# A change to a kernel

A Trainium2 kernel in Tile for eight cores. Each change is traced through the code before it is run; then its result is given, and at the end why.

## The inputs

From the reference program:

~~~python
kernel_name = 'mk_xattn_seq_d2_seqx_r4_44d6f7'
~~~

The reference program's inputs, by name, type and shape, before any split over the cores:

~~~text
x: bfloat16 [2, 512, 320]
ctx_768: bfloat16 [2, 1024, 192]
L0_xattn_Wq: bfloat16 [320, 320]
L0_xattn_Wk: bfloat16 [192, 320]
L0_xattn_Wv: bfloat16 [192, 320]
L0_xattn_Wq_ca: bfloat16 [4, 320]
L0_xattn_Wk_ca: bfloat16 [192, 320]
L0_xattn_Wv_ca: bfloat16 [192, 320]
L0_xattn_Wout: bfloat16 [320, 320]
L0_xattn_b_out: bfloat16 [320]
L1_xattn_n1_g: bfloat16 [320]
L1_xattn_n1_b: bfloat16 [320]
L1_xattn_q1: bfloat16 [320, 320]
L1_xattn_k1: bfloat16 [320, 320]
L1_xattn_v1: bfloat16 [320, 320]
L1_xattn_o1_w: bfloat16 [320, 320]
L1_xattn_o1_b: bfloat16 [320]
L1_xattn_n2_g: bfloat16 [320]
L1_xattn_n2_b: bfloat16 [320]
L1_xattn_q2: bfloat16 [320, 320]
L1_xattn_k2: bfloat16 [192, 320]
L1_xattn_v2: bfloat16 [192, 320]
L1_xattn_o2_w: bfloat16 [320, 320]
L1_xattn_o2_b: bfloat16 [320]
L1_xattn_n3_g: bfloat16 [320]
L1_xattn_n3_b: bfloat16 [320]
L1_xattn_ff_w1: bfloat16 [320, 2560]
L1_xattn_ff_b1: bfloat16 [2560]
L1_xattn_ff_w2: bfloat16 [1280, 320]
L1_xattn_ff_b2: bfloat16 [320]
~~~

## The kernel

This version passes the check below. Parts that the changes do not touch are left out, as marked.

~~~python
import numpy as np
import ml_dtypes
from concourse import bass, mybir
from concourse.kernels.custom_comms.operand import DstId, remote_transfer
from concourse.libnrt import (
    PhysicalAddress,
    get_dma_mask_from_physical,
    logical_to_physical_core_id,
)
BF = mybir.dt.bfloat16
F32 = mybir.dt.float32
ACT = mybir.ActivationFunctionType
ALU = mybir.AluOpType
POOL = mybir.EngineType.Pool
EPS = 1e-5
CW = 51
def input_shard_spec():
    return {}
def _phys(node4):
    return [logical_to_physical_core_id(lg, node4, trn_type="TRN2") for lg in range(128)]
def _bf(a):
    return np.ascontiguousarray(np.asarray(a, np.float32).astype(ml_dtypes.bfloat16))
def _ap(base, *dims):
    return bass.AP(base.tensor, base.offset, [base.ap[0], *[list(d) for d in dims]])
def kernel(tc, ins, outs):
    nc = tc.nc
    out = outs[0]
    V, A, PE, G, SP = nc.vector, nc.scalar, nc.tensor, nc.gpsimd, nc.sync
    I = {k: v for k, v in ins.items()}
# ... lines 30 to 58 left out
    with tc.sbuf_pool(name="yp", bufs=1) as yp, ExitStack() as st:
        wp = st.enter_context(tc.sbuf_pool(name="wp", bufs=1))
        kp = st.enter_context(tc.sbuf_pool(name="kp", bufs=2))
        pp = st.enter_context(tc.sbuf_pool(name="pp", bufs=4))
        psO = st.enter_context(tc.psum_pool(name="psO", bufs=2))
# ... lines 64 to 66 left out
        def wt(name, shape, dt=BF):
            return wp.tile(shape, dt, name=name)
# ... lines 69 to 76 left out
        A.dma_start(out=ident[:], in_=c_id[:, :])
# ... lines 78 to 89 left out
        A.dma_start(out=wqca[:, :, 0:40], in_=W0("Wq_ca")[:].rearrange("p (h d) -> p h d", h=8))
        def slc(name, src, p, k):
            t = wt(name, [p, k, 80])
            A.dma_start(out=t[:], in_=src[:, bass.ds(aquad * 80, 80)].rearrange("(c p) n -> p c n", p=p))
            return t
# ... lines 95 to 104 left out
        def ld192(eng, name, src, pad=0):
            t = wt(name, [96, 2, 320 + pad])
            eng.dma_start(out=t[:, :, 0:320], in_=src[:].rearrange("(c p) n -> p c n", p=96))
            return t
        def ld320(eng, name, src, n=320, pad=0):
            t = wt(name, [128, 3, n + pad])
            eng.dma_start(out=t[:, 0:2, 0:n], in_=src[0:256, :].rearrange("(c p) n -> p c n", p=128))
            eng.dma_start(out=t[0:64, 2, 0:n], in_=src[256:320, :])
            G.memset(t[64:128, 2, :], 0.0)
            return t
        def ldrow(eng, name, src, n=320):
            t = wt(name, [64, n])
            eng.dma_start(out=t[:], in_=src[:].unsqueeze(0).to_broadcast([64, n]))
            return t
# ... lines 119 to 126 left out
        G.tensor_copy(out=mask[:], in_=maskb[:])
# ... lines 128 to 151 left out
        def load_ff(after):
            V.tensor_copy(out=w1[0:1, 0:2, 0:1], in_=after)
            V.tensor_copy(out=w2[0:1, 0:2, 0:1], in_=after)
            SP.dma_start(out=w1[:, 0:2, :], in_=W1("ff_w1")[0:256, :].rearrange("(c p) n -> p c n", p=128))
            G.memset(w1[64:128, 2, :], 0.0)
            SP.dma_start(out=w1[0:64, 2, :], in_=W1("ff_w1")[256:320, :])
            SP.dma_start(out=w1[64:65, 2, :], in_=W1("ff_b1")[:].unsqueeze(0))
            SP.dma_start(out=w2[:], in_=W1("ff_w2")[:].rearrange("(c p) n -> p c n", p=128))
        fb2 = ldrow(SP, "fb2", W1("ff_b2"))
        def dup_tail(w):
            kn = w.shape[1]
            if kn == 2:
                G.tensor_copy(out=w[:, :, 320:384], in_=w[:, :, 256:320])
            else:
                G.tensor_copy(out=w[:, :, 320:384], in_=w[:, :, 256:320])
# ... lines 167 to 169 left out
        G.memset(rall[:], 1.0)
        nhalf = wt("nhalf", [64, 1], F32)
        G.memset(nhalf[:], -0.5)
        v0a = wt("v0a", [128, 8, 2, 41])
        G.memset(v0a[:, :, :, 40:41], 1.0)
# ... lines 175 to 199 left out
        ybuf = yp.tile([128, 8, 324], BF, name="ybuf")
# ... lines 201 to 226 left out
        def flat(t):
            return t.rearrange("p a b -> p (a b)") if len(t.shape) == 3 else t
# ... lines 229 to 243 left out
        def send_kv(h):
            def vdst(r):
                return vall[h][64 * (r % 2) : 64 * (r % 2) + 64, r // 2, :]
            send_group(h, 4, lambda r, d: [(flat(ks[h][:]), kall[h][:, r, :])], [kall[h][:]])
            send_group(8 + h, 4, lambda r, d: [(flat(vs[h][:]), vdst(r))], [vall[h][:]])
        def send_o(h):
            def build(r, d):
                return [(on0[h][64 * (d % 2) : 64 * (d % 2) + 64, d // 2, :], orv[h][:, r * 80 : (r + 1) * 80])]
            send_group(5 + h, 4, build, [orv[h][:]])
        def send_k2():
            def build(r, d):
                return [(flat(k2o[:]), k2r[:, r, :]), (v2o[:].rearrange("p c t d -> p (c t d)"), v2r[:, r, :])]
            send_group(7, 2, build, [k2r[:], v2r[:]])
        def send_y(h):
            for arm in tc.SwitchCoreId([POOL], n=narm):
                r = arm.logical % 8
                [(dst, m)] = peers(arm, [0], 8)
                cc.remote_dma_fused([
                    remote_transfer(dst_ids=[dst], dma_engine_mask=m, remote_sem=cc.sems[2 + h].sem,
                                    src=ypay[h][:], dst=ybuf[64 * h : 64 * h + 64, r, :])
                ])
                if r == 0:
                    cc.wait_inc(cc.sems[2 + h], 64, acquire=[ybuf[:]])
        def M(shape, dt=F32, name="M"):
            return psM.tile(shape, dt, name="M")
        def dup(base, n, step=160, cnt=64):
            return _ap(base, (step, 2), (1, cnt))
        def mm(o, l, r, start, stop, **kw):
            return PE.matmul(o, lhsT=l, rhs=r, start=start, stop=stop, **kw)
        bank = [None]
        def keep(n=1, w=180):
            for _ in range(n):
                mm(bank[0][:, 330 : 330 + w], zer[:, 0:128], zer[:, 0:w], False, False, skip_group_check=True)
        def newO(n=1):
            O = psO.tile([128, 512], F32, name="O")
            for _ in range(n):
                mm(O[:, :], zer[:, 0:128], zer[:], True, False, skip_group_check=True)
            bank[0] = O
            return O
        nl = [0]
        def rcp(src, p):
            n = int(np.prod(src.shape[1:]))
            r = rall[0:p, nl[0] : nl[0] + n]
            nl[0] += n
            if len(src.shape) == 3:
                r = r.rearrange("p (a b) -> p a b", a=src.shape[1])
            V.reciprocal(out=r, in_=src)
            return r
        KC = ((0, 128), (1, 128), (2, 64))
        pe = tc.manual_schedule(engines={mybir.EngineType.PE})
        st.enter_context(pe)
        class Pipe:
            def __init__(self):
                self.q = []
                self.auto = True
            def add(self, scores, outputs):
                P = scores()
                self.q.append(lambda: outputs(P))
            def pop(self):
                self.q.pop(0)()
            def push(self, scores, outputs):
                self.add(scores, outputs)
                if self.auto and len(self.q) > 2:
                    self.pop()
            def flush(self):
                while self.q:
                    self.q.pop(0)()
        pipe = Pipe()
        Oca = newO(9)
        xbT = wt("xbT", [128, 4, 512])
        for c in range(4):
            o, i = xa[:, c, :, 0:40], xb[:, c].rearrange("p (h d) -> p h d", h=8)
            V.tensor_copy(out=o, in_=i)
        xps = [psS.tile([128, 2, 512], F32, name="S")[:, 0].bitcast(BF).rearrange("p (t n) -> p t n", t=2) for _ in range(2)]
        for c in range(4):
            for t in range(4):
                PE.transpose(xps[t // 2][:, t % 2, c * 128 : (c + 1) * 128],
                             xa[:, c, 2 * t : 2 * t + 2, :].rearrange("p h d -> p (h d)"), ident[:])
        V.tensor_copy(out=xbT[:, 0:2, :], in_=xps[0])
        A.copy(out=xbT[:, 2:4, :], in_=xps[1])
        ps = M([128, 4, CW])
        for t in range(4):
            mm(ps[:, t, :], wqca[:, 2 * t : 2 * t + 2, :].rearrange("p h d -> p (h d)"), cat[:], True, True)
        qc = wt("qc", [128, 4, CW])
        V.tensor_copy(out=qc[:], in_=ps[:])
        for _ in range(4):
            mm(Oca[:, :], zer[:, 0:128], zer[:], True, False, skip_group_check=True)
        V.tensor_copy(out=wqp[0:40, :, :, 0:40], in_=wqs[0:40].rearrange("p c (h d) -> p c h d", h=2))
        V.tensor_copy(out=wqp[64:104, :, :, 0:40], in_=wqs[64:104].rearrange("p c (h d) -> p c h d", h=2))
        V.tensor_copy(out=wkp[:, :, :, 0:40], in_=wks[:].rearrange("p c (h d) -> p c h d", h=2))
        ctxT = wt("ctxT", [96, 2, 1024])
        def ctx_tr(hf, ks=(0, 1)):
            for k in ks:
                ps = M([96, 512], BF)
                for c in range(4):
                    PE.transpose(ps[:, c * 128 : (c + 1) * 128], ctx[:, hf * 4 + c, 96 * k : 96 * k + 96], ident[:])
                if k == 0 or hf:
                    V.tensor_copy(out=ctxT[:, k, hf * 512 : hf * 512 + 512], in_=ps[:])
                else:
                    A.copy(out=ctxT[:, k, hf * 512 : hf * 512 + 512], in_=ps[:])
        q0T = wt("q0T", [128, 512])
        def q0proj():
            ps = M([128, 512])
            for t in range(4):
                mm(ps[:], wqp[:, t].rearrange("p h d -> p (h d)"), xbT[:, t, :], t == 0, t == 3)
            V.tensor_copy(out=q0T[:], in_=ps[:])
        k0T = wt("k0T", [128, 1024])
        def k0proj(hf):
            ps = M([128, 512])
            for k in range(2):
                mm(ps[:], wkp[:, k].rearrange("p h d -> p (h d)"), ctxT[:, k, hf * 512 : hf * 512 + 512], k == 0, k == 1)
            (V.tensor_copy if hf else A.copy)(out=k0T[:, hf * 512 : hf * 512 + 512], in_=ps[:])
        def v0proj(hf):
            ps = M([128, 4, 80])
            for c in range(4):
                for k in range(2):
                    mm(ps[:, c, :], ctxT[:, k, (hf * 4 + c) * 128 : (hf * 4 + c + 1) * 128], wvs[:, k, :], k == 0, k == 1)
            V.tensor_copy(out=v0a[:, 4 * hf : 4 * hf + 4, :, 0:40], in_=ps[:].rearrange("p c (h d) -> p c h d", h=2))
        S40 = 40.0**-0.5
        Ocav = Oca[0:CW, 0:328].rearrange("p (h d) -> p h d", h=8)
        def ca_scores(g):
            S = psS.tile([128, 2, 512], F32, name="S")
            for c in range(2):
                for t in range(4):
                    for i in range(2):
                        o = (c * 4 + t) * CW
                        r = slice(64 * i, 64 * i + 64)
                        mm(S[:, i, o : o + CW], xbT[r, t, (2 * g + c) * 128 : (2 * g + c + 1) * 128], qc[r, t, :], True, True)
            P = pp.tile([128, 2, 8 * CW], BF, name="Pc")
            A.activation(P[:], S[:, :, 0 : 8 * CW], ACT.Exp, scale=S40)
            return P
        def ca_out(g, P):
            for c in range(2):
                for hd in range(8):
                    o = (c * 4 + hd // 2) * CW
                    mm(Ocav[:, hd, :], P[:, hd % 2, o : o + CW], xa[:, 2 * g + c, hd, 0:41],
                       False, g == 1 and c == 1, skip_group_check=True)
        def norm_ca(O, name):
            rc = rcp(O[:, :, 40], CW)
            hs = wt(name, [CW, 384])
            V.memset(hs[:, 320:384], 0.0)
            V.tensor_tensor(out=hs[:, 0:320].rearrange("p (h d) -> p h d", h=8), in0=O[:, :, 0:40],
                            in1=rc.unsqueeze(2).to_broadcast([CW, 8, 40]), op=ALU.mult)
            return hs
        ctx_tr(0)
        Pc0 = ca_scores(0)
        q0proj()
        k0proj(0)
        Pc1 = ca_scores(1)
        v0proj(0)
        O0 = [None, None]
        on0 = [wt("on0_%d" % h, [128, 2, 80]) for h in range(2)]
        q0v = q0T[:].rearrange("p (r h q) -> p r h q", r=4, h=2)
        def l0_scores(h, g):
            S = psS.tile([128, 2, 512], F32, name="S")
            for c in range(2):
                for hd in range(2):
                    mm(S[:, hd, c * 256 : (c + 1) * 256], k0T[64 * hd : 64 * hd + 64, (2 * g + c) * 128 : (2 * g + c + 1) * 128],
                       q0v[64 * hd : 64 * hd + 64, :, h, :], True, True)
            P = pp.tile([128, 2, 512], BF, name="P")
            A.activation(P[:], S[:], ACT.Exp, scale=S40)
            return P
        def l0_out(h, g, P):
            if O0[h] is None:
                Oh = newO()
                O0[h] = Oh[:, 0:164].rearrange("p (a b d) -> p a b d", a=2, b=2)
            n = 128 if g < 2 else 127
            for c in range(2):
                for b in range(2):
                    for hd in range(2):
                        mm(O0[h][:, b, hd, :], P[0:n, hd, c * 256 + b * 128 : c * 256 + b * 128 + 128], v0a[0:n, 2 * g + c, hd, :],
                           False, g == 3 and c == 1, skip_group_check=True)
            if g == 3:
                l0_done(h)
        def l0_group(h, g):
            pipe.add(lambda: l0_scores(h, g), lambda P: l0_out(h, g, P))
        def l0_done(h):
            rc = rcp(O0[h][:, :, :, 40], 128)
            V.tensor_tensor(out=on0[h][:].rearrange("p b (h d) -> p b h d", h=2), in0=O0[h][:, :, :, 0:40],
                            in1=rc.unsqueeze(3).to_broadcast([128, 2, 2, 40]), op=ALU.mult)
            send_o(h)
        def tr64(src):
            ps = M([128, 3, 64], BF)
            for c in range(3):
                PE.transpose(ps[:, c, :], src[:, c * 128 : (c + 1) * 128], ident[0:64, 0:64])
            OT = kp.tile([128, 3, 64], BF, name="OT")
            V.tensor_copy(out=OT[:], in_=ps[:])
            return OT
        def o_norm(O, npair, d, h):
            rc = rcp(O[:, :, 2 * d], 128)
            On = Onp[h][:, 0:320].rearrange("p (t i d) -> p t i d", t=npair, i=2)
            for i in range(2):
                sl = slice(64 * i, 64 * i + 64)
                V.tensor_tensor(out=On[:, :, i, :], in0=O[sl, :, i * d : (i + 1) * d],
                                in1=rc[sl].unsqueeze(2).to_broadcast([64, npair, d]), op=ALU.mult)
                yield
        def newX():
            return psO.tile([128, 512], F32, name="O")[0:64, 0:320]
        def o_proj(OT, w, resid, name, h, bnext):
            ps = M([64, 320])
            for c in range(3):
                mm(ps[:], OT[:, c, :], w[:, c, :], c == 0, c == 2)
            x = wt("%s%d" % (name, h), [64, 320], F32)
            V.tensor_tensor(out=x[:], in0=ps[:], in1=resid, op=ALU.add)
            xn = wt("%s%dn" % (name, h), [64, 320], F32)
            return x, xn, bnext
        def resid_next(x, xn, bnext):
            G.tensor_tensor(out=xn[:], in0=x, in1=bnext[:], op=ALU.add)
        def stats(x):
            return moments(bnstats(x))
        def bnstats(x):
            bs = kp.tile([64, 6], F32, name="bs")
            V.bn_stats(out=bs[:], in_=x)
            return bs
        def moments(bs):
            ag = kp.tile([64, 2], F32, name="ag")
            V.bn_aggr(out=ag[:], in_=bs[:])
            rs = kp.tile([64, 1], F32, name="rs")
            ve = kp.tile([64, 1], F32, name="ve")
            V.tensor_scalar(out=ve[:], in0=ag[:, 1:2], scalar1=EPS, scalar2=None, op0=ALU.add)
            G.tensor_tensor(out=rs[:], in0=ve[:], in1=nhalf[:], op=ALU.pow)
            return ag, rs
        def centred(x, ag, rs, h):
            V.tensor_scalar(out=zp[h][:, 0:320], in0=x, scalar1=ag[:, 0:1], scalar2=rs[:], op0=ALU.subtract, op1=ALU.mult)
        def turned(h):
            ps = M([128, 2, 64], BF)
            pb = M([128, 64], BF)
            tp = (ps[:, 0, :], pb[:], ps[:, 1, :])
            for c in range(3):
                PE.transpose(tp[c], zp[h][:, c * 128 : (c + 1) * 128], ident[0:64, 0:64])
            return tp
        def affine(tp, s, h):
            for c in range(3):
                g, b = lnT[:, c, 2 * s : 2 * s + 1], lnT[:, c, 2 * s + 1 : 2 * s + 2]
                o = hT[s][h][c][:, 0:64]
                if c == 1:
                    A.activation(o, tp[c], ACT.Identity, scale=g, bias=b)
                else:
                    V.tensor_scalar(out=o, in0=tp[c], scalar1=g, scalar2=b, op0=ALU.mult, op1=ALU.add)
            if s and (s, h) not in ((2, 1), (1, 0)):
                keep(3)
            return hT[s][h]
        def scaled(x, ag, rs, s, h):
            centred(x, ag, rs, h)
            return affine(turned(h), s, h)
        def lnorm(x, s, h):
            return scaled(x, *stats(x), s, h)
        def qkT(w, hs, ps=None):
            ps = M([128, 3, 64]) if ps is None else ps
            for u in range(3):
                for c in range(3):
                    mm(ps[:, u, :], w[:, c, 128 * u : 128 * u + 128], hs[c][:, 0:64], c == 0, c == 2)
            return ps
        def qbd(ps, act=False, other=None):
            qb = kp.tile([128, 3, 4, 64], BF, name="qb")
            if act:
                for j in range(4):
                    A.activation(qb[:, :, j, :], ps[:], ACT.Identity, scale=mask[:, j : j + 1])
                return qb
            if other is not None:
                V.tensor_tensor(out=qb[:, :, 0:2, :], in0=ps[:].unsqueeze(2).to_broadcast([128, 3, 2, 64]),
                                in1=mask[:, 0:2].unsqueeze(1).unsqueeze(3).to_broadcast([128, 3, 2, 64]), op=ALU.mult)
                for j in (2, 3):
                    A.activation(qb[:, :, j, :], other, ACT.Identity, scale=mask[:, j : j + 1])
                return qb
            qt = kp.tile([128, 3, 64], BF, name="qt")
            V.tensor_copy(out=qt[:], in_=ps[:])
            for j in range(4):
                V.tensor_scalar(out=qb[:, :, j, :], in0=qt[:], scalar1=mask[:, j : j + 1], scalar2=None, op0=ALU.mult)
            return qb
        def l1_main(O, qb, kfn, vfn, fill=True):
            def scores():
                S = psS.tile([128, 2, 512], F32, name="S")
                for u in range(2):
                    for j in range(2):
                        mm(S[:, j, u * 256 : (u + 1) * 256], kfn(64 * j, u),
                           qb()[64 * j : 64 * j + 64, u].rearrange("p s q -> p (s q)"), True, True)
                P = pp.tile([128, 2, 512], BF, name="P")
                A.activation(P[:], S[:], ACT.Exp, scale=0.25)
                return P
            def outputs(P):
                for j in range(2):
                    for u in range(2):
                        for s in range(2):
                            o = u * 256 + s * 128
                            p = 4 * u + 2 * j + s
                            mm(O()[:, p, :], P[:, j, o : o + 128], vfn(p), False, False, skip_group_check=True)
                if fill:
                    keep(2)
            pipe.push(scores, outputs)
        def l1_tail(O, qb, kfns, vfns, last, fill=True):
            n = len(kfns)
            w = 256 * (n // 2)
            def scores():
                S = psS.tile([128, 2, 512], F32, name="S")
                for c in range(n):
                    b = 64 * (c % 2)
                    mm(S[:, c % 2, (c // 2) * 256 : (c // 2) * 256 + 256], kfns[c](b, 2),
                       qb()[b : b + 64, 2].rearrange("p s q -> p (s q)"), True, True)
                P = pp.tile([128, 2, 512], BF, name="P")
                A.activation(P[:, :, 0:w], S[:, :, 0:w], ACT.Exp, scale=0.25)
                return P
            def outputs(P):
                for c in range(n):
                    for s in range(2):
                        o = (c // 2) * 256 + s * 128
                        mm(O()[:, 8 + s, :], P[:, c % 2, o : o + 128], vfns[c](8 + s), False, last and c == n - 1,
                           skip_group_check=True)
                if fill:
                    keep(2)
            pipe.push(scores, outputs)
        tok = [_ap(ctxT[:, k, 4 * 128 + 127 : 4 * 128 + 128], (128, 4)) for k in range(2)]
        def tok_bd():
            t = wt("tokbd", [128, 2, 3, 8, 4])
            ps = M([128, 2, 3, 4])
            for i, w in enumerate((wkca, wvca)):
                for c in range(3):
                    for k in range(2):
                        mm(ps[:, i, c, :], w[:, k, 128 * c : 128 * c + 128], tok[k], k == 0, k == 1)
            for c in range(3):
                mk = mask[:, 6 + 8 * c : 14 + 8 * c].unsqueeze(1).unsqueeze(3).to_broadcast([128, 2, 8, 4])
                V.tensor_tensor(out=t[:, :, c], in0=ps[:, :, c].unsqueeze(2).to_broadcast([128, 2, 8, 4]), in1=mk, op=ALU.mult)
            return t
        X1, QB1 = [None, None], [None, None]
        def chainA(h):
            OT = tr64(orv[h])
            yield
            x1 = newX()
            for c in range(3):
                mm(x1, OT[:, c, :], wout[:, c, :], c == 0, False)
            mm(x1, P2T[:, 64 * h : 64 * h + 64], caU[:, h, :], False, True)
            yield
            bs = bnstats(x1)
            yield
            ar = moments(bs)
            yield
            centred(x1, *ar, h)
            yield
            tp = turned(h)
            yield
            hs = affine(tp, 0, h)
            yield
            pk = qkT(k1, hs)
            V.tensor_copy(out=ks[h][:].rearrange("p q u -> p u q"), in_=pk[:])
            ps = M([128, 320]) if h else psS.tile([128, 2, 512], F32, name="S")[:, 0, 0:320]
            for c in range(3):
                mm(ps, hs[c][:], v1[:, c, :], c == 0, c == 2)
            A.copy(out=vs[h][:, :, 0:32], in_=ps[0:64, :].rearrange("p (t d) -> p t d", t=10))
            send_kv(h)
            yield
            other = None
            if h == 0:
                ps, other = (qkT(q1, hs, psS.tile([128, 2, 512], F32, name="S")[:, 0, 0:192].rearrange("p (u q) -> p u q", u=3))
                             for _ in range(2))
            else:
                ps = qkT(q1, hs)
            yield
            QB1[h] = qbd(ps, other=other)
            yield
            X1[h] = wt("x1n%d" % h, [64, 320], F32)
            V.tensor_tensor(out=X1[h][:], in0=x1, in1=o1b[:], op=ALU.add)
            yield
        def step(g, n=1):
            for _ in range(n):
                next(g, None)
        def k2v2():
            dup_tail(k2)
            ctoT = wt("ctoT", [96, 2, 256])
            ps = psS.tile([128, 2, 512], F32, name="S")[0:96, 0].bitcast(BF)[:, 0:512].rearrange("p (k n) -> p k n", k=2)
            for k in range(2):
                for c in range(2):
                    PE.transpose(ps[:, k, c * 128 : c * 128 + 128], ctxo[:, c, 96 * k : 96 * k + 96], ident[:])
            A.copy(out=ctoT[:], in_=ps)
            yield
            S = psS.tile([128, 2, 512], F32, name="S")
            for u in range(3):
                for k in range(2):
                    mm(S[:, u // 2, (u % 2) * 256 : (u % 2) * 256 + 256], k2[:, k, 128 * u : 128 * u + 128], ctoT[:, k, :],
                       k == 0, k == 1)
            A.copy(out=k2o[:].rearrange("p u n -> p (u n)"), in_=S[:].rearrange("p a b -> p (a b)")[:, 0:768])
            yield
            S = psS.tile([128, 2, 512], F32, name="S")
            for c in range(2):
                for k in range(2):
                    mm(S[:, c, 0:320], ctoT[:, k, c * 128 : (c + 1) * 128], v2[:, k, :], k == 0, k == 1)
            A.copy(out=v2o[:, :, :, 0:32], in_=S[:, :, 0:320].rearrange("p c (t d) -> p c t d", t=10))
            yield
        def dump(n):
            t = psS.tile([128, 2, 512], F32, name="S")[:, 0]
            for _ in range(n):
                mm(t, zer[:, 0:128], zer[:], True, False, skip_group_check=True)
            return t
        def newO1(h):
            O1[h] = newO()[:, 0:330].rearrange("p (t d) -> p t d", t=10)
        cA = [chainA(0), chainA(1)]
        O1 = [None, None]
        dve = st.enter_context(ExitStack())
        dve.enter_context(tc.manual_schedule(engines={mybir.EngineType.DVE}))
        id2 = wt("id2", [128, 64])
        for i in range(2):
            G.tensor_copy(out=id2[64 * i : 64 * i + 64, :], in_=ident[64 * i : 64 * i + 64, 64 * i : 64 * i + 64])
        P2T = wt("P2T", [128, 128])
        G.memset(P2T[:], 0.0)
        G.memset(P2T[32:33, :], 1.0)
        G.tensor_copy(out=P2T[64:128, :].rearrange("p (h q) -> p h q", h=2),
                      in_=ident[64:128, 64:128].unsqueeze(1).to_broadcast([64, 2, 64]))
        lnT = wt("lnT", [128, 3, 6], F32)
        V.memset(lnT[64:128, 2, :], 0.0)
        V.memset(lnT[64:65, 2, 5:6], 1.0)
        dup_tail(k1)
        dup_tail(q1)
        l0_group(0, 0)
        ctx_tr(1)
        l0_group(0, 1)
        ca_out(0, Pc0)
        k0proj(1)
        l0_group(1, 0)
        ca_out(1, Pc1)
        cahs = norm_ca(Ocav, "cahs1")
        pipe.pop()
        l0_group(0, 2)
        v0proj(1)
        bd = tok_bd()
        pipe.pop()
        l0_group(0, 3)
        caT = wt("caT", [128, 3, CW])
        ps = M([128, 3, 64], BF)
        for c in range(3):
            PE.transpose(ps[:, c, 0:CW], cahs[:, c * 128 : c * 128 + 128], ident[0:CW, 0:CW])
        V.tensor_copy(out=caT[:], in_=ps[:, :, 0:CW])
        pipe.pop()
        l0_group(1, 1)
        q2T = wt("q2T", [128, 3, CW])
        ps = M([128, 3, CW])
        for u in range(3):
            for c in range(3):
                mm(ps[:, u, :], wq[:, c, 128 * u : 128 * u + 128], caT[:, c, :], c == 0, c == 2)
        V.tensor_copy(out=q2T[:], in_=ps[:])
        pipe.pop()
        pipe.pop()
        l0_group(1, 2)
        ps = M([CW, 8, 4])
        for c in range(3):
            mm(ps[:].rearrange("p h t -> p (h t)"), q2T[:, c, :], bd[:, 0, c].rearrange("p h t -> p (h t)"), c == 0, c == 2)
        P2 = wt("P2", [CW, 8, 4], F32)
        A.activation(P2[:], ps[:], ACT.Exp, scale=S40)
        P2s = wt("P2s", [CW, 8], F32)
        V.tensor_reduce(out=P2s[:], in_=P2[:], axis=mybir.AxisListType.X, op=ALU.add)
        rc = rcp(P2s[:], CW)
        P2n = wt("P2n", [CW, 32])
        V.tensor_tensor(out=P2n[:].rearrange("p (h t) -> p h t", h=8), in0=P2[:],
                        in1=rc.unsqueeze(2).to_broadcast([CW, 8, 4]), op=ALU.mult)
        ps = M([128, 3, 6], BF)
        for c, n in KC:
            PE.transpose(ps[0:n, c, :], lnv[:, c * 128 : c * 128 + n], ident[0:6, 0:6])
        V.tensor_copy(out=lnT[:, 0:2, :], in_=ps[:, 0:2, :])
        V.tensor_copy(out=lnT[0:64, 2, :], in_=ps[0:64, 2, :])
        l0_group(1, 3)
        pipe.pop()
        kv = k2v2()
        step(kv)
        ps = M([32, 320])
        for c in range(3):
            mm(ps[:], bd[:, 1, c].rearrange("p h t -> p (h t)"), wout[:, c, :], c == 0, c == 2)
        V.tensor_copy(out=caU[0:32, 0, :], in_=ps[:])
        A.copy(out=caU[0:32, 1, :], in_=ps[:])
        pipe.pop()
        pipe.pop()
        step(cA[0])
        ps = M([32, 128])
        mm(ps[:], P2n[:], gt[:], True, True)
        V.tensor_copy(out=P2T[0:32, :], in_=ps[:])
        dump(1)
        step(cA[0], 3)
        step(kv)
        step(cA[1])
        dump(1)
        step(cA[1])
        step(cA[0])
        step(cA[0])
        step(kv)
        step(cA[1])
        step(cA[0])
        step(cA[1])
        step(cA[0])
        step(cA[1])
        step(cA[0])
        step(cA[1], 2)
        step(cA[0])
        step(cA[1])
        step(cA[0])
        def kself(kh, c):
            def f(base, u):
                return _ap(kall[kh][base : base + 64, 2 * c, u : u + 1], (3, 128))
            return f
        def vself(kh, c):
            return lambda p: vall[kh][:, c, p * 33 : (p + 1) * 33]
        def selftail(qh):
            ch = [(kh, c) for kh in range(2) for c in range(2)]
            l1_tail(lambda: O1[qh], lambda: QB1[qh], [kself(*a) for a in ch], [vself(*a) for a in ch], True, False)
        def selfmain(qh, kh, c):
            l1_main(lambda: O1[qh], lambda: QB1[qh], kself(kh, c), vself(kh, c), (qh, kh, c) != (0, 1, 1))
        selfmain(0, 0, 0)
        newO1(0)
        step(cA[1], 3)
        selfmain(0, 0, 1)
        send_k2()
        selfmain(0, 1, 0)
        newO1(1)
        selfmain(0, 1, 1)
        selftail(0)
        def chain(h, O, s, w, resid, bnext, after, fold=None, halves=False):
            for i, _ in enumerate(o_norm(O[h], 10, 16, h)):
                if i or halves:
                    yield
            OT = tr64(Onp[h])
            if fold:
                x = newX()
                mm(x, id2[:], fold()[:], True, False)
            yield
            if fold:
                for c in range(3):
                    mm(x, OT[:, c, :], w[:, c, :], False, c == 2)
                xn = wt("x%d_%dn" % (s, h), [64, 320], F32) if s == 1 else None
            else:
                x, xn, _ = o_proj(OT, w, resid(), "x%d_" % s, h, bnext)
                x = x[:]
            yield
            ar = stats(x)
            yield
            centred(x, *ar, h)
            yield
            tp = turned(h)
            yield
            hs = affine(tp, s, h)
            yield
            after(hs, x if s == 2 and fold else xn)
            yield
            if fold:
                if s == 1:
                    V.tensor_tensor(out=xn[:], in0=x, in1=bnext[:], op=ALU.add)
            else:
                resid_next(x, xn, bnext)
            yield
        def split(name, x):
            t = wt(name, [128, 320])
            V.tensor_copy(out=t[0:64], in_=x)
            V.tensor_tensor(out=t[64:128], in0=x, in1=t[0:64], op=ALU.subtract)
            return t
        def chainB(h):
            def after(hs, xn):
                other = None
                if h == 0:
                    S = psS.tile([128, 2, 512], F32, name="S")[:, 0, 0:192].rearrange("p (u q) -> p u q", u=3)
                    other = qkT(q2, hs, S)
                QB2[h] = qbd(qkT(q2, hs), other=other)
                X2[h] = xn
            return chain(h, O1, 1, o1, lambda: X1[h][:], o2b, after, (lambda: R1) if h == 0 else None, h == 1)
        dup_tail(q2)
        X2, QB2 = [None, None], [None, None]
        cB = [chainB(0), chainB(1)]
        R1 = split("r1", X1[0][:])
        pipe.auto = False
        selfmain(1, 0, 0)
        pipe.pop()
        pipe.pop()
        step(cB[0])
        selfmain(1, 0, 1)
        pipe.pop()
        selfmain(1, 1, 0)
        step(cB[0], 2)
        selfmain(1, 1, 1)
        step(cB[0])
        pipe.pop()
        selftail(1)
        pipe.pop()
        step(cB[0])
        pipe.pop()
        step(cB[0])
        pipe.pop()
        pipe.auto = True
        bank[0] = dump(2)
        step(cB[0])
        step(cB[1], 2)
        step(cB[0])
        def kx(c):
            def f(base, u):
                return k2r[base : base + 64, c // 2, u * 256 + (c % 2) * 128 : u * 256 + (c % 2) * 128 + 128]
            return f
        def vx(c):
            return lambda p: v2r[:, c // 2, (c % 2) * 330 + p * 33 : (c % 2) * 330 + (p + 1) * 33]
        O2 = [None, None]
        def cross(h, g, c):
            if O2[h] is None:
                O2[h] = newO()[:, 0:330].rearrange("p (t d) -> p t d", t=10)
            O, qb = lambda: O2[h], lambda: QB2[h]
            if c < 4:
                l1_main(O, qb, kx(4 * g + c), vx(4 * g + c))
            else:
                cs = range(4 * g, 4 * g + 4)
                l1_tail(O, qb, [kx(c) for c in cs], [vx(c) for c in cs], g == 1, (h, g) != (1, 1))
        X3, H3 = [None, None], [None, None]
        def chainC(h):
            def after(hs, xn):
                H3[h], X3[h] = hs, xn
            return chain(h, O2, 2, o2, lambda: X2[h][:], fb2, after, (lambda: R2) if h == 1 else None)
        def ff(h):
            hs = H3[h]
            S = [[None, None], [None, None]]
            def proj(part, k):
                f = S[part][k] = psF.tile([128, 512], F32, name="f")[:, 0:320]
                for i in range(5):
                    u = 5 * part + i
                    for c in range(3):
                        mm(f[:, i * 64 : (i + 1) * 64], w1[:, c, 1280 * k + u * 128 : 1280 * k + (u + 1) * 128], hs[c][:],
                           c == 0, c == 2)
                return f
            def gelu(part):
                ge = kp.tile([128, 320], BF, name="ge")
                A.activation(ge[:], proj(part, 1), ACT.Gelu)
                return ge
            def gated(part, ge):
                pr = kp.tile([128, 320], BF, name="pr")
                V.tensor_tensor(out=pr[:], in0=S[part][0], in1=ge[:], op=ALU.mult)
                return pr
            ge0 = gelu(0)
            yield
            proj(0, 0)
            yield
            pr0 = gated(0, ge0)
            yield
            ge1 = gelu(1)
            yield
            proj(1, 0)
            yield
            pr1 = gated(1, ge1)
            yield
            y = X3[1] if h else newX()
            for part, pr in enumerate((pr0, pr1)):
                for i in range(5):
                    u = 5 * part + i
                    mm(y, pr[:, i * 64 : (i + 1) * 64], w2[:, u, :], u == 0 and not h, u == 9, skip_group_check=True)
                yield
            V.tensor_tensor(out=ypay[h][:, 0:320], in0=y, in1=fb2[:] if h else X3[h][:], op=ALU.add)
            send_y(h)
        def store(h):
            SP.dma_start(out=out[:].flatten_outer_dims().rearrange("(r a p) f -> a p r f", r=8, a=2)[h],
                         in_=ybuf[64 * h : 64 * h + 64, :, 0:320])
        def check_sums():
            ok = wt("okf", [128, 64], F32)
            cnt = wt("okc", [128, 1])
            V.tensor_scalar(out=ok[:], in0=rall[:], scalar1=1e-30, scalar2=None, op0=ALU.is_gt)
            V.scalar_tensor_tensor(out=ok[:], in0=rall[:], scalar=1e20, in1=ok[:], op0=ALU.is_lt, op1=ALU.mult)
            yield
            with nc.allow_low_precision("counts up to 64 are exact in bf16"):
                V.tensor_reduce(out=cnt[:], in_=ok[:], axis=mybir.AxisListType.X, op=ALU.add)
            yield
            ps = M([64, 1])
            mm(ps[:], ones[:], cnt[:], True, True)
            V.tensor_scalar(out=ypay[0][:, 320:321], in0=ps[:], scalar1=128.0 * 64, scalar2=None, op0=ALU.not_equal)
        cC = [chainC(0), chainC(1)]
        F = [ff(0), ff(1)]
        sB = {0: 1, 1: 2, 2: 1, 5: 2, 6: 1, 7: 1}
        for g in range(2):
            for c in range(5):
                cross(0, g, c)
                step(cB[1], sB.get(5 * g + c, 0))
                if g == 0 and c == 0:
                    step(cB[0])
                    load_ff(QB2[0][0:1, 0:2, 0, 0:1])
        R2 = split("r2", X2[1][:])
        dve.close()
        sC = {1: 1, 2: 1, 3: 2, 4: 1, 7: 2, 8: 1, 9: 1}
        for g in range(2):
            for c in range(5):
                cross(1, g, c)
                step(cC[0], sC.get(5 * g + c, 0))
        pipe.flush()
        scores.close()
        psF = st.enter_context(tc.psum_pool(name="psF", bufs=4))
        check = check_sums()
        dve = st.enter_context(ExitStack())
        dve.enter_context(tc.manual_schedule(engines={mybir.EngineType.DVE}))
        step(cC[1])
        step(F[0], 2)
        step(check)
        step(cC[1])
        step(F[0])
        step(cC[1])
        step(F[0], 2)
        step(cC[1])
        step(check)
        step(F[0], 2)
        step(cC[1])
        step(check)
        step(cC[1])
        step(F[0])
        step(cC[1], 2)
        step(F[0])
        dve.close()
        store(0)
        flag = yp.tile([1, 1], mybir.dt.int32, name="flag")
        fl = yp.tile([1, 8], mybir.dt.float32, name="fl")
        G.tensor_copy(out=fl[:], in_=ybuf[0:1, :, 320:321].rearrange("p r o -> p (r o)"))
        for n in (4, 2, 1):
            G.tensor_tensor(out=fl[:, 0:n], in0=fl[:, 0:n], in1=fl[:, n : 2 * n], op=ALU.add)
        G.tensor_copy(out=flag[:], in_=fl[:, 0:1])
        step(F[1], 12)
        tc.no_sync_barrier()
        bad = nc.values_load(flag[0:1, 0:1])
        cc.wait_inc(cc.sems[4], passed.remote_sem_inc(), acquire=[ybuf[:]])
        st.close()
        with tc.If(bad == 0, preferred_fallthrough_block=False) as fine:
            store(1)
        with fine.Else():
            _guarded(tc, I, out, c_id, c_id320, c_g192)
def _guarded(tc, I, out, c_id, c_id320, c_g192):
    nc = tc.nc
    V, A, PE, G = nc.vector, nc.scalar, nc.tensor, nc.gpsimd
    W0 = lambda n: I["L0_xattn_" + n]
    W1 = lambda n: I["L1_xattn_" + n]
    X = mybir.AxisListType.X
    def chunks(n):
        return [(i, min(128, n - 128 * i)) for i in range((n + 127) // 128)]
    with (
        tc.sbuf_pool(name="gw", bufs=1) as gw,
        tc.sbuf_pool(name="gk", bufs=1) as gk,
        tc.psum_pool(name="gS", bufs=1) as gS,
        tc.psum_pool(name="gM", bufs=2) as gM,
    ):
        def wt(name, shape, dt=BF):
            return gw.tile(shape, dt, name="g_" + name)
        def kt(name, shape, dt=BF):
            return gk.tile(shape, dt, name="g_" + name)
        def M(shape, dt=F32):
            return gM.tile(shape, dt, name="g_M")
        def mm(o, l, r, start, stop):
            PE.matmul(o, lhsT=l, rhs=r, start=start, stop=stop)
        ident = wt("ident", [128, 128])
        A.dma_start(out=ident[:], in_=c_id[:, :])
        def row(name, src):
            t = wt(name, [128, 320])
            A.dma_start(out=t[:], in_=src[:].unsqueeze(0).to_broadcast([128, 320]))
            return t
        def transposed(dst, src, k):
            for c, n in chunks(k):
                for t in range(src.shape[1]):
                    ps = M([128, 128], BF)
                    PE.transpose(ps[0:n, :], src[:, t, c * 128 : c * 128 + n], ident[:])
                    V.tensor_copy(out=dst[0:n, c, t * 128 : (t + 1) * 128], in_=ps[0:n, :])
        def weight(t, src):
            for c, n in chunks(src.shape[0]):
                A.dma_start(out=t[0:n, c, :], in_=src[c * 128 : c * 128 + n, :])
            return t
        def attention(acc, xq, kq, wq, xk, kk, wk, wv, nk, d, wo):
            scale = float(d) ** -0.5
            with tc.For_i(0, 320, d) as o:
# ... lines 1001 to 1025 left out
                for t in range(4):
                    S = gS.tile([128, 1024], F32, name="g_S")
# ... lines 1028 to 1031 left out
                    V.tensor_reduce(out=mx[:], in_=S[:, 0:nk], axis=X, op=ALU.max)
                    V.tensor_scalar(out=mx[:], in0=mx[:], scalar1=-scale, scalar2=None, op0=ALU.mult)
                    P = kt("P", [128, 1024])
                    A.activation(P[:, 0:nk], S[:, 0:nk], ACT.Exp, scale=scale, bias=mx[:, 0:1])
                    l = kt("l", [128, 1], F32)
                    V.tensor_reduce(out=l[:], in_=P[:, 0:nk], axis=X, op=ALU.add)
                    V.reciprocal(out=l[:], in_=l[:])
                    PT = kt("PT", [128, 8, 128])
# ... lines 1040 to 1044 left out
                    O = M([128, d])
                    for j, m in js:
                        mm(O[:], PT[0:m, j, :], v[0:m, j, :], j == 0, j == len(js) - 1)
                    On = kt("On", [128, d])
                    V.tensor_scalar(out=On[:], in0=O[:], scalar1=l[:, 0:1], scalar2=None, op0=ALU.mult)
                    ps = M([d, 128], BF)
                    PE.transpose(ps[:], On[:], ident[:])
                    OT = kt("OT", [d, 128])
                    V.tensor_copy(out=OT[:], in_=ps[:])
                    y = M([128, 320])
                    mm(y[:], OT[:], to[:], True, True)
                    V.tensor_tensor(out=acc[:, t, :], in0=y[:], in1=acc[:, t, :], op=ALU.add)
        x = wt("x", [128, 4, 320], F32)
        xh = wt("xh", [128, 4, 320])
# ... lines 1059 to 1068 left out
        A.dma_start(out=b1[:], in_=W1("ff_b1")[:].rearrange("(u p) -> u p", p=128))
# ... lines 1070 to 1072 left out
        V.tensor_copy(out=b1T[:], in_=ps[:])
# ... lines 1074 to 1077 left out
        ln = [(row("g%d" % i, W1("n%d_g" % i)), row("h%d" % i, W1("n%d_b" % i))) for i in (1, 2, 3)]
        def add(i):
            V.tensor_tensor(out=x[:], in0=x[:], in1=acc[:], op=ALU.add)
            V.tensor_tensor(out=x[:], in0=x[:], in1=bs[i][:].unsqueeze(1).to_broadcast([128, 4, 320]), op=ALU.add)
        def lnorm(i):
            for t in range(4):
                s = kt("s", [128, 6], F32)
                V.bn_stats(out=s[:], in_=x[:, t, :])
                ag = kt("ag", [128, 2], F32)
                V.bn_aggr(out=ag[:], in_=s[:])
                V.tensor_scalar(out=ag[:, 1:2], in0=ag[:, 1:2], scalar1=EPS, scalar2=None, op0=ALU.add)
                rs = kt("rs", [128, 1], F32)
                G.tensor_tensor(out=rs[:], in0=ag[:, 1:2], in1=half[:], op=ALU.pow)
                z = kt("z", [128, 320], F32)
                V.tensor_scalar(out=z[:], in0=x[:, t, :], scalar1=ag[:, 0:1], scalar2=rs[:, 0:1], op0=ALU.subtract, op1=ALU.mult)
                V.tensor_tensor(out=z[:], in0=z[:], in1=ln[i][0][:], op=ALU.mult)
                V.tensor_tensor(out=xh[:, t, :], in0=z[:], in1=ln[i][1][:], op=ALU.add)
            transposed(xT, xh[:], 320)
        xf, of, cf = (t[:].flatten_outer_dims() for t in (I["x"], out, I["ctx_768"]))
        cqT = wt("cqT", [128, 3, 512])
        with tc.For_i(0, 1024, 512) as b:
# ... lines 1099 to 1115 left out
            attention(acc, xT, 320, W0("Wq"), ctxT, 192, W0("Wk"), W0("Wv"), 1020, 40, W0("Wout"))
            add(0)
            lnorm(0)
            V.memset(acc[:], 0.0)
            attention(acc, xT, 320, W1("q1"), xT, 320, W1("k1"), W1("v1"), 512, 16, W1("o1_w"))
            add(1)
            lnorm(1)
            V.memset(acc[:], 0.0)
            attention(acc, xT, 320, W1("q2"), ctxT, 192, W1("k2"), W1("v2"), 1024, 16, W1("o2_w"))
            add(2)
            lnorm(2)
            for u in range(10):
# ... lines 1128 to 1132 left out
                A.activation(ge[:], g[:], ACT.Gelu, bias=b1T[:, 10 + u : 11 + u])
                V.scalar_tensor_tensor(out=pr[:, u, :], in0=a[:], scalar=b1T[:, u : u + 1], in1=ge[:], op0=ALU.add, op1=ALU.mult)
            for t in range(4):
                y = M([128, 320])
                for u in range(10):
                    mm(y[:], pr[:, u, 128 * t : 128 * t + 128], w2[:, u, :], u == 0, u == 9)
                V.tensor_copy(out=acc[:, t, :], in_=y[:])
            add(3)
            V.tensor_copy(out=xh[:], in_=x[:])
            A.dma_start(out=rows(of), in_=xh[:])
~~~

## The check

Each version is built for the chip and then run in the instruction-level simulator with its race detector on. The run must end, and the outputs must be finite and agree with the reference within bounds. A version can fail by a data race, a semaphore race, a deadlock, NaN or inf, wrong values, a read of memory that it has not written, or a refusal by the build. The simulator fills memory that was never written with NaN and refuses most reads of bytes that still belong to an earlier tile. Tile gives a tile its slot at its first write; tiles of one tag take their slots in the order in which the code first writes them, while other ready work may be reordered; a deadlock over slots is found when the kernel is built. The race detector takes semaphore waits and drains, with what follows from them, as order. Queue order serves between TensorE's matmuls and transposes, except in the row-tile case below; on another engine it does not order a compute instruction's write after an earlier compute instruction's read, whatever the distance. It also counts as data races, when nothing orders them, two engines on one PSUM bank and 32-partition quadrant, reads included; two matmuls from different row tiles of one tiling mode into one bank and quadrant; and two Pool instructions in which different Q7 cores both read or both write the same 16 partitions, the cores being counted from each operand's start partition. A wait on an engine's compute instruction covers its earlier compute instructions. Most reads of SBUF or PSUM bytes last written under another tensor's name are refused, padding included.

## Change 1, to the kernel above

~~~diff
--- before.py
+++ after.py
@@ -459,9 +459,7 @@
             ag = kp.tile([64, 2], F32, name="ag")
             V.bn_aggr(out=ag[:], in_=bs[:])
             rs = kp.tile([64, 1], F32, name="rs")
-            ve = kp.tile([64, 1], F32, name="ve")
-            V.tensor_scalar(out=ve[:], in0=ag[:, 1:2], scalar1=EPS, scalar2=None, op0=ALU.add)
-            G.tensor_tensor(out=rs[:], in0=ve[:], in1=nhalf[:], op=ALU.pow)
+            G.scalar_tensor_tensor(out=rs[:], in0=ag[:, 1:2], scalar=EPS, in1=nhalf[:], op0=ALU.add, op1=ALU.pow)
             return ag, rs
         def centred(x, ag, rs, h):
             V.tensor_scalar(out=zp[h][:, 0:320], in0=x, scalar1=ag[:, 0:1], scalar2=rs[:], op0=ALU.subtract, op1=ALU.mult)
@@ -749,8 +747,8 @@
         selfmain(0, 0, 1)
         send_k2()
         selfmain(0, 1, 0)
+        selfmain(0, 1, 1)
         newO1(1)
-        selfmain(0, 1, 1)
         selftail(0)
         def chain(h, O, s, w, resid, bnext, after, fold=None, halves=False):
             for i, _ in enumerate(o_norm(O[h], 10, 16, h)):
@@ -809,9 +807,10 @@
         pipe.pop()
         step(cB[0])
         selfmain(1, 0, 1)
-        pipe.pop()
         selfmain(1, 1, 0)
-        step(cB[0], 2)
+        step(cB[0])
+        pipe.pop()
+        step(cB[0])
         selfmain(1, 1, 1)
         step(cB[0])
         pipe.pop()
~~~

### Trace

1. Hunks in order.
   - Hunk 1 (`moments`): removes tag `ve` of pool `kp` and one VectorE add. The Pool `tensor_tensor` pow becomes a Pool `scalar_tensor_tensor` on `ag[:, 1:2]`, EPS and `nhalf`, writing `rs` [64,1] F32.
   - Hunk 2: `newO1(1)`, a tile of tag `O` in `psO` (2 bufs), is written after `selfmain(0, 1, 1)`; `bank[0]` changes later.
   - Hunk 3: one `pipe.pop()` moves past `selfmain(1, 1, 0)` and the first of two `step(cB[0])`. Touched: tags `P` (4 bufs), `S`, `O`, and TensorE order.

2. Hunk 1, value. The new form reads as (in0 op0 scalar) op1 in1, the order that `check_sums` relies on: is_lt against 1e20, then mult by `ok`. It gives (var + EPS)^(-0.5), as before. `nhalf` is filled by `G.memset(nhalf[:], -0.5)` under its own name. `ag` is written by `V.bn_aggr` just above. No operand is unwritten.

3. Hunk 1, order. Does Pool now read `ag` before VectorE has finished it? This is a tracked tile dependency, so Tile emits the wait on `bn_aggr`. The next VectorE user, `centred`, reads `ag` and `rs` and waits for Pool. Reuse of an `ag` slot two calls later must now also wait for the Pool read, through that tile's release. Any such Pool instruction depends only on earlier work, so no cycle forms. Partitions 0 to 63 belong to the same Q7 cores for both inputs, `ag` and `nhalf`, and the output.

4. Hunk 1, legality. All operands are F32 in SBUF, none in PSUM, so the Pool ban on PSUM is not touched. They all start at partition 0. Pow already runs on Pool here as `op=ALU.pow`, and `scalar_tensor_tensor` runs on VectorE in `check_sums`. Whether Pool accepts this opcode with pow as second operation is not stated; the Trainium skill does not say. This remains an open doubt, not a finding.

5. Hunk 2, queue. Call the self groups a=(0,0,0), b=(0,0,1), c=(0,1,0), d=(0,1,1), t0=tail. Pushing c makes three entries and pops a; pushing d pops b; pushing t0 pops c, leaving [d,t0]. a, b and c all write O1[0], which `newO1(0)` has already cleared. Does anything touch O1[1] before its new place? The first (1,…) output is popped much later, so no.

6. Hunk 2, `keep`. Popping b runs `keep(2)`, now with `bank[0]` at O1[0] instead of O1[1]. It writes columns 330 to 509. The O1 view is 0:330, and `newO` has written all 512 columns with zeros and start True. Zero is added onto zero and no attention column is touched. O1[0] is still live, since d and t0 follow. Popping c then uses O1[1], cleared by the moved line before `selftail(0)`.

7. Hunk 2, slots. The order in tag `O` remains x1(0), x1(1), O1[0], O1[1]. O1[1] needs x1(1), whose last reader is the VectorE add into `X1[1]`, traced by `step(cA[1], 3)` earlier. That add needs no later TensorE work. d's scores need `S` slots freed by exponentials that depend on earlier scores, so issuing them first closes no cycle.

8. Hunk 3, queue. After `selfmain(1, 0, 0)` (e) the queue is [d,t0,e]; two pops leave [e]. Then f=(1,0,1) and g=(1,1,0) make [e,f,g]. One chain step runs, e is popped, another step runs, and h=(1,1,1) makes [f,g,h]. Popping f and pushing t1 gives [g,h,t1]. At most three `P` tiles await output, against `bufs=4`. From h onward the contents equal the old sequence.

9. Hunk 3, could the pop of e meet the residual's bank? The first `step(cB[0])` has run both `o_norm` halves, because `halves` is false for h=0. The next step turns `Onp[0]` and writes `x = newX()` into O1[0]'s released slot with start True. The pop of e writes O1[1], the other slot, and its `keep(2)` goes there too since `newX` does not set `bank[0]`. The later `mm(x, OT...)` with start False therefore continues its own group, with no clear of its bank between.

10. Hunk 3, VectorE is in manual order. A pop of e and the scores of g contain only TensorE and ScalarE work, so VectorE order is unchanged. The step before the pop waits on `o_norm` after t0, already issued on TensorE. Nothing there waits for e. `QB1[1]` is set by chain A earlier.

11. The reorderings close on `bufs=4`, on two distinct `psO` slots and on `newO1(1)` preceding every use of O1[1]. The riskiest new access is the Pool read of `ag[:, 1:2]`, closed by Tile's dependency on `V.bn_aggr(out=ag[:], in_=bs[:])`. The remaining risk is a build refusal of the Pool opcode, which no printed line shows. The forecast is a pass, with refusal as the main alternative.

Verdict before the run: it passes the check (chance of passing: 66 in 100).

### Result

The version was refused by the build.

~~~text
ValueError: I-1734: Engine Pool is invalid for TensorScalarPtr instruction. Must be DVE. A scalar_tensor_tensor runs only on the Vector engine (DVE), and the compiler refuses the program. Use nc.vector.scalar_tensor_tensor
~~~

## Why change 1 failed

Another version passed the same check. Against the failing version:

~~~diff
--- before.py
+++ after.py
@@ -459,7 +459,9 @@
             ag = kp.tile([64, 2], F32, name="ag")
             V.bn_aggr(out=ag[:], in_=bs[:])
             rs = kp.tile([64, 1], F32, name="rs")
-            G.scalar_tensor_tensor(out=rs[:], in0=ag[:, 1:2], scalar=EPS, in1=nhalf[:], op0=ALU.add, op1=ALU.pow)
+            ve = kp.tile([64, 1], F32, name="ve")
+            V.tensor_scalar(out=ve[:], in0=ag[:, 1:2], scalar1=EPS, scalar2=None, op0=ALU.add)
+            G.tensor_tensor(out=rs[:], in0=ve[:], in1=nhalf[:], op=ALU.pow)
             return ag, rs
         def centred(x, ag, rs, h):
             V.tensor_scalar(out=zp[h][:, 0:320], in0=x, scalar1=ag[:, 0:1], scalar2=rs[:], op0=ALU.subtract, op1=ALU.mult)
~~~

The build stops on hunk 1. The failing line is `G.scalar_tensor_tensor(out=rs[:], in0=ag[:, 1:2], scalar=EPS, in1=nhalf[:], op0=ALU.add, op1=ALU.pow)`. `G` is `nc.gpsimd`, so the fused add and power is issued as a Pool instruction. The message names it a `TensorScalarPtr` instruction, says "Engine Pool is invalid" and "Must be DVE", and adds that a `scalar_tensor_tensor` runs only on the Vector engine.

The deciding rule comes from the message. It is a rule about opcode and engine, so the F32 SBUF operands, their start partitions and the values play no part.

The repair restores the `ve` tile, `V.tensor_scalar(out=ve[:], ...)` for the add, and `G.tensor_tensor(out=rs[:], in0=ve[:], in1=nhalf[:], op=ALU.pow)`. The add returns to VectorE, and Pool keeps only a plain two-tensor power, which the passing version shows the build accepts there. This cures the fault rather than silencing a check, because the refused instruction no longer exists. The other two hunks of change 1 stay in the version that passed.

On a chip. The build refuses this version, so no program exists and nothing reaches a chip.

The trace in hindsight. Step 4 states nothing false but stops short; the false step is the forecast in step 11. Step 4 noted that "`scalar_tensor_tensor` runs on VectorE in `check_sums`" and that pow "already runs on Pool", but these are two different instructions: Pool's pow is a `G.tensor_tensor`. The engine of the combined form was then left as "an open doubt, not a finding", and step 11 forecast a pass over it. The printed code gave a hint: every other `scalar_tensor_tensor`, in `check_sums` and in `_guarded`, is issued through `V`, and `lnorm` in `_guarded` also does the EPS add with `V.tensor_scalar` before its Pool pow. That pattern is not proof, but it should have weighed more than a residual risk.

Step 11 did name refusal of this opcode as the main alternative. The conclusions of steps 5 to 10 on the reorderings fit the passing version, which keeps them. Step 7's list of tag `O` tiles covers only the stretch around the change; `Oca` and the two `O0` banks come before, and the later `newX` tiles and the two `O2` banks come after.

To carry over. When a change fuses two elementwise operations into one instruction on Pool, check that this instruction itself may run on Pool: here a `tensor_tensor` with pow was accepted there and a `scalar_tensor_tensor` was refused as Vector-only.
